# Completion tracking for the output stores of a hand-synchronised ViT block (patch embedding, attention, quantised FFN)

A Trainium2 kernel in raw Bass, reviewed for correctness before it was run.

## The reference

~~~python
import numpy as np
import jax
import jax.numpy as jnp
def _softmax(x, axis=-1):
    return jax.nn.softmax(x, axis=axis)
def _gelu(x):
    return jax.nn.gelu(x, approximate=True)
def _silu(x):
    return jax.nn.silu(x)
def _sigmoid(x):
    return jax.nn.sigmoid(x)
def _layernorm(x, axis=-1, eps=1e-05):
    m = jnp.mean(x, axis=axis, keepdims=True)
    v = jnp.var(x, axis=axis, keepdims=True)
    return (x - m) / jnp.sqrt(v + eps)
def _scatter_add(tgt, idx, src, axis=0):
    return tgt.at[idx].add(src)
def _segment_sum(src, seg, n):
    return jax.ops.segment_sum(src, seg, n)
kernel_name = 'mk_vit_tower_cls_d1_tok_img1024_r4_c936fc'
def setup_inputs(seed: int=0):
    np.random.seed(seed)
    _w = jnp.asarray
    def _rec_inputs():
        import jax
        import jax.numpy as jnp
        _rk = jax.random.key(seed)
        x = -0.000356955 + 1 * jax.random.normal(jax.random.fold_in(_rk, 1), (16, 3, 112, 112), jnp.float32)
        cls_tok = 0.02 * jax.random.normal(jax.random.fold_in(_rk, 5), (1, 1, 256), jnp.float32)
        return (x, cls_tok)
    x, cls_tok = _rec_inputs()
    def _L0_tok_setup():
        import jax, jax.numpy as jnp
        import numpy as np
        PH, PW = (16, 16)
        key = jax.random.key(seed)
        k1, k2 = jax.random.split(key)
        B, C, H, W_ = (128, 3, 224, 224)
        embed_dim = 256
        patch_dim = C * PH * PW
        x = jax.random.normal(k1, (B, C, H, W_), dtype=jnp.float32)
        W = jax.random.normal(k2, (embed_dim, patch_dim), dtype=jnp.float32) * 0.02
        b = jnp.zeros((embed_dim,), dtype=jnp.float32)
        return {'x': x, 'W': W, 'b': b}
    _L0_tok_all = _L0_tok_setup()
    _L0_tok_in = {k: v for k, v in _L0_tok_all.items() if k in ('W', 'b')}
    del _L0_tok_all
    def _L0_attn_setup():
        import math
        import jax, jax.numpy as jnp
        import numpy as np
        HEADS = 16
        key = jax.random.key(seed)
        k1, k2, k3, k4, k5 = jax.random.split(key, 5)
        B, S, D = (2, 512, 256)
        return {'x': jax.random.normal(k1, (B, S, D), dtype=jnp.float32), 'Wqkv': jax.random.normal(k2, (3 * D, D), dtype=jnp.float32) * (1.0 / math.sqrt(D)), 'bqkv': jax.random.normal(k3, (3 * D,), dtype=jnp.float32) * 0.02, 'Wo': jax.random.normal(k4, (D, D), dtype=jnp.float32) * (1.0 / math.sqrt(D)), 'bo': jax.random.normal(k5, (D,), dtype=jnp.float32) * 0.02}
    _L0_attn_all = _L0_attn_setup()
    _L0_attn_in = {k: v for k, v in _L0_attn_all.items() if k in ('Wqkv', 'bqkv', 'Wo', 'bo')}
    del _L0_attn_all
    def _L0_ffn_setup():
        import jax, jax.numpy as jnp
        import numpy as np
        EXP_W, MAN_W = (4, 3)
        EXP_MAC, MAN_MAC = (5, 10)
        B, S, D = (8, 512, 256)
        H = 4 * D
        def float_quantize(x, exp, man):
            bias = 2 ** (exp - 1) - 1
            min_exp = 1 - bias
            max_val = (2.0 - 2.0 ** (-man)) * 2.0 ** bias
            ax = jnp.abs(x)
            e = jnp.floor(jnp.log2(jnp.where(ax > 0, ax, 1.0)))
            e = jnp.maximum(e, float(min_exp))
            scale = jnp.exp2(e - man)
            q = jnp.round(x / scale) * scale
            q = jnp.where(jnp.abs(q) > max_val, jnp.sign(x) * jnp.inf, q)
            return jnp.where(ax == 0, x, q)
        key = jax.random.key(seed)
        k = jax.random.split(key, 5)
        return {'x': jax.random.normal(k[0], (B, S, D), dtype=jnp.float32), 'w1': jax.random.normal(k[1], (H, D), dtype=jnp.float32) * 0.02, 'b1': jax.random.normal(k[2], (H,), dtype=jnp.float32) * 0.02, 'w2': jax.random.normal(k[3], (D, H), dtype=jnp.float32) * 0.02, 'b2': jax.random.normal(k[4], (D,), dtype=jnp.float32) * 0.02}
    _L0_ffn_all = _L0_ffn_setup()
    _L0_ffn_in = {k: v for k, v in _L0_ffn_all.items() if k in ('w1', 'b1', 'w2', 'b2')}
    del _L0_ffn_all
    return {'x': x, 'cls_tok': cls_tok, 'L0_tok_W': _L0_tok_in['W'], 'L0_tok_b': _L0_tok_in['b'], 'L0_attn_Wqkv': _L0_attn_in['Wqkv'], 'L0_attn_bqkv': _L0_attn_in['bqkv'], 'L0_attn_Wo': _L0_attn_in['Wo'], 'L0_attn_bo': _L0_attn_in['bo'], 'L0_ffn_w1': _L0_ffn_in['w1'], 'L0_ffn_b1': _L0_ffn_in['b1'], 'L0_ffn_w2': _L0_ffn_in['w2'], 'L0_ffn_b2': _L0_ffn_in['b2']}
def reference(x, cls_tok, L0_tok_W, L0_tok_b, L0_attn_Wqkv, L0_attn_bqkv, L0_attn_Wo, L0_attn_bo, L0_ffn_w1, L0_ffn_b1, L0_ffn_w2, L0_ffn_b2):
    import jax
    import jax.numpy as jnp
    def _L0_tok_ref(x, W, b):
        import jax, jax.numpy as jnp
        import numpy as np
        PH, PW = (16, 16)
        B, C, H, Wd = x.shape
        nh, nw = (H // PH, Wd // PW)
        p = x.reshape(B, C, nh, PH, nw, PW).transpose(0, 2, 4, 1, 3, 5)
        p = p.reshape(B, nh * nw, C * PH * PW)
        return jnp.einsum('bnp,dp->bnd', p, W) + b
    def _L0_attn_ref(x, Wqkv, bqkv, Wo, bo):
        import math
        import jax, jax.numpy as jnp
        import numpy as np
        HEADS = 16
        B, S, D = x.shape
        H = HEADS
        hd = D // H
        qkv = x @ Wqkv.T + bqkv
        qkv = qkv.reshape(B, H, S, 3 * hd)
        q, k, v = jnp.split(qkv, 3, axis=-1)
        scores = jnp.einsum('bhsd,bhtd->bhst', q, k) * (1.0 / math.sqrt(hd))
        attn = jax.nn.softmax(scores, axis=-1)
        vals = jnp.einsum('bhst,bhtd->bhsd', attn, v)
        vals = vals.reshape(B, S, D)
        return vals @ Wo.T + bo
    def _L0_ffn_ref(x, w1, b1, w2, b2):
        import jax, jax.numpy as jnp
        import numpy as np
        EXP_W, MAN_W = (4, 3)
        EXP_MAC, MAN_MAC = (5, 10)
        B, S, D = (8, 512, 256)
        H = 4 * D
        def float_quantize(x, exp, man):
            bias = 2 ** (exp - 1) - 1
            min_exp = 1 - bias
            max_val = (2.0 - 2.0 ** (-man)) * 2.0 ** bias
            ax = jnp.abs(x)
            e = jnp.floor(jnp.log2(jnp.where(ax > 0, ax, 1.0)))
            e = jnp.maximum(e, float(min_exp))
            scale = jnp.exp2(e - man)
            q = jnp.round(x / scale) * scale
            q = jnp.where(jnp.abs(q) > max_val, jnp.sign(x) * jnp.inf, q)
            return jnp.where(ax == 0, x, q)
        h = jax.nn.relu(jnp.einsum('bsd,hd->bsh', x, w1) + b1)
        hq = float_quantize(h, EXP_W, MAN_W)
        wq = float_quantize(w2, EXP_W, MAN_W)
        bq = float_quantize(b2, EXP_MAC, MAN_MAC)
        out = jnp.einsum('bsh,dh->bsd', hq, wq) + bq
        out = float_quantize(out, EXP_MAC, MAN_MAC)
        return out
    h = _L0_tok_ref(x, L0_tok_W, L0_tok_b)
    h = jnp.concatenate([jnp.broadcast_to(cls_tok, (h.shape[0], 1, h.shape[2])), h], axis=1)
    h = h + _L0_attn_ref(_layernorm(h, axis=-1), L0_attn_Wqkv, L0_attn_bqkv, L0_attn_Wo, L0_attn_bo)
    h = h + _L0_ffn_ref(_layernorm(h, axis=-1), L0_ffn_w1, L0_ffn_b1, L0_ffn_w2, L0_ffn_b2)
    return h
_drawn_inputs = setup_inputs
def setup_inputs(seed=0):
    import zlib
    import numpy as np
    out = dict(_drawn_inputs(seed))
    spreads = {'L0_tok_b': (0.0, 0.1)}
    factors = {'L0_attn_bqkv': 3.516, 'L0_ffn_b1': 3.585}
    for name, (base, spread) in spreads.items():
        noise = np.random.default_rng([zlib.crc32(name.encode()), seed]).standard_normal(out[name].shape)
        drawn = base * np.exp(spread * noise) if base else spread * noise
        out[name] = jnp.asarray(drawn.astype(out[name].dtype))
    for name, factor in factors.items():
        out[name] = (out[name] * factor).astype(out[name].dtype)
    return out
~~~

## The kernel before

This version failed with a semaphore race:

~~~text
SemaphoreRace: Pool (I-2367) waits for semaphore $117 out_stored >= 16, which can be met by SP (I-81) (incremented it to 16) and also by SP (I-87) (incremented it to 64): on hardware the wait may pass after either.
~~~

~~~python
from contextlib import ExitStack
import concourse.bass as bass
from concourse import mybir
ALU = mybir.AluOpType
ACT = mybir.ActivationFunctionType
AX_X = mybir.AxisListType.X
F32 = mybir.dt.float32
F32R = mybir.dt.float32r
F16 = mybir.dt.float16
F8 = mybir.dt.float8e4
P = 128
IMAGES, TOKENS, D = 16, 50, 256
TILE = 2 * TOKENS
TILES = IMAGES * TOKENS // TILE
PATCH_DIM = 768
KP = PATCH_DIM // P
KD = D // P
HEADS, HD = 16, 16
CHUNK = 3 * HD
QKV = HEADS * CHUNK
QUADS, QTOK = 4, 25
ROWS = QTOK * HEADS
QH = ROWS // TOKENS
SLOT = 64
LEAD = SLOT - TOKENS
FF = 4 * D
KF = FF // P
HALF = TILES // 2
EPS = 1e-5
SCALE = float(HD) ** -0.5
XRING = 4
WCHUNKS = 3
BIASES = D + QKV + D + D
def build(nc, xt, wt, wqkvt, wot, w1t, w2t, b1t, bias_rows, constants, out):
    with ExitStack() as ctx:
        def sb(name, shape, dt=F32):
            return ctx.enter_context(nc.sbuf_tensor(name, shape, dt))
        def sem(name):
            return ctx.enter_context(nc.semaphore(name))
        def halves(name, shape):
            return sb(name + "_hi", shape, F32R), sb(name + "_lo", shape, F32R)
        x_sb = sb("x_sb", [P, XRING, KP, TILE])
        x_h = halves("x", [P, XRING, KP, TILE])
        stage_a = sb("stage_a", [P, KD * FF])
        stage_b = sb("stage_b", [P, KF * D])
        w_sb = stage_a[:, 0:KP * D].rearrange("p (k n) -> p k n", k=KP)
        w1_sb = stage_a[:, :].rearrange("p (k n) -> p k n", k=KD)
        wqkv_sb = stage_b[:, 0:KD * QKV].rearrange("p (k n) -> p k n", k=KD)
        w2_sb = stage_b[:, :].rearrange("p (k n) -> p k n", k=KF)
        wo_sb = sb("wo_sb", [P, KD, D])
        w_h = halves("w", [P, KP, D])
        wqkv_h = halves("wqkv", [P, KD, QKV])
        wo_h = halves("wo", [P, KD, D])
        w1_h = halves("w1", [P, KD, FF])
        w2_q = sb("w2_q", [P, KF, D], F8)
        b1_sb = sb("b1_sb", [P, KF])
        rows_sb = sb("rows_sb", [2, BIASES])
        const_sb = sb("const_sb", [P, 3 * P])
        ident = const_sb[:, 0:P]
        pick_cls = const_sb[0:2, P:P + TILE]
        pick_row0 = const_sb[0:2, 2 * P:3 * P]
        tok_add = sb("tok_add", [TILE, D])
        bqkv_sb = sb("bqkv_sb", [P, QKV])
        bo_sb = sb("bo_sb", [TILE, D])
        b2_q = sb("b2_q", [TILE, D], F16)
        minus_half = sb("minus_half", [TILE, 1])
        h0 = sb("h0", [TILE, 2, D])
        h0_bo = sb("h0_bo", [TILE, TILES, D])
        h1 = h0_bo
        stats = sb("stats", [TILE, 2, 2, 6])
        mv = sb("mv", [TILE, 2, 2, 2])
        var_eps = sb("var_eps", [TILE, 2, 2])
        rstd = sb("rstd", [TILE, 2, 2])
        xn = sb("xn", [TILE, 2, D])
        xn2 = sb("xn2", [TILE, 2, D])
        xnT_h = halves("xnT", [P, 2, KD, QUADS, 32])
        qkv_sb = sb("qkv_sb", [P, 2, QKV])
        qT = sb("qT", [P, 2, 512])
        kT = sb("kT", [P, 2, LEAD + 512])
        v_sb = sb("v_sb", [P, 2, 16, 32])
        shifted = sb("shifted", [P, 2, QH // 2, 2 * TOKENS])
        probs = sb("probs", [P, 2, QH // 2, P])
        probsT = sb("probsT", [P, 2, QH, TOKENS])
        att = sb("att", [P, 2, HEADS, 32])
        rsum = sb("rsum", [P, 2, HEADS])
        rmax = sb("rmax", [P, 2, QH])
        vals = sb("vals", [P, 2, HEADS, HD])
        valsT_h = halves("valsT", [P, 2, KD, QUADS, QTOK])
        xn2T_h = halves("xn2T", [P, KD, TILES, TILE])
        hq = sb("hq", [P, 2, KF, HALF, TILE], F8)
        ff16 = sb("ff16", [TILE, 2, D], F16)
        out_sb = sb("out_sb", [TILE, 4, D])
        psum = ctx.enter_context(nc.psum_tensor("psum", [P, 8, 512], F32))
        p_scores = psum[:, 0:2, :].rearrange("p b (g s) -> p b g s", s=SLOT)
        p_vT = psum[:, 2, :]
        p_probsT = psum[:, 2:4, :]
        p_turn2 = psum[:, 2, 0:KD * TILE]
        p_att = psum[:, 4, :]
        p_wide = psum[:, 5:7, :]
        p_valsT = psum[:, 7, 0:KD * P]
        p_proj = psum[0:TILE, 7, 0:D]
        p_ff2 = psum[0:TILE, 0:2, 0:D]
        def p_patch(t):
            return psum[0:TILE, {0: 5, 1: 7, 2: 4, 3: 7}.get(t, 5), 0:D]
        def p_turn1(t):
            return psum[:, 2 if t < 2 else 6, 0:KD * TILE]
        x_in = [sem(f"x_in{t}") for t in range(TILES)]
        w_in = [sem(f"w_in{c}") for c in range(WCHUNKS)]
        wqkv_in = sem("wqkv_in")
        wo_in = sem("wo_in")
        w1_in = sem("w1_in")
        w2_in = sem("w2_in")
        const_in = sem("const_in")
        b1_in = sem("b1_in")
        out_stored = sem("out_stored")
        pe_bias = sem("pe_bias")
        pe_patch = sem("pe_patch")
        pe_turn1 = sem("pe_turn1")
        pe_qkv = sem("pe_qkv")
        pe_vT = sem("pe_vT")
        pe_scores = sem("pe_scores")
        pe_probsT = sem("pe_probsT")
        pe_att_even = sem("pe_att_even")
        pe_att = sem("pe_att")
        pe_valsT = sem("pe_valsT")
        pe_proj = sem("pe_proj")
        pe_turn2 = sem("pe_turn2")
        pe_ff1 = sem("pe_ff1")
        pe_ff2 = sem("pe_ff2")
        dve_init = sem("dve_init")
        dve_bias = sem("dve_bias")
        w_lo_done = sem("w_lo_done")
        wqkv_lo_done = sem("wqkv_lo_done")
        x01_lo_done = sem("x01_lo_done")
        h0_done = sem("h0_done")
        stats1_done = sem("stats1_done")
        mv1_done = sem("mv1_done")
        xn_done = sem("xn_done")
        xnT_done = sem("xnT_done")
        qkv_done = sem("qkv_done")
        qT_done = sem("qT_done")
        kT_done = sem("kT_done")
        max_done = sem("max_done")
        shifted_done = sem("shifted_done")
        att_turned = sem("att_turned")
        rsum_done = sem("rsum_done")
        vals_done = sem("vals_done")
        valsT_done = sem("valsT_done")
        h1_done = sem("h1_done")
        stats2_done = sem("stats2_done")
        mv2_done = sem("mv2_done")
        xn2_done = sem("xn2_done")
        xn2T_done = sem("xn2T_done")
        ff16_done = sem("ff16_done")
        w_hi_done = sem("w_hi_done")
        wqkv_hi_done = sem("wqkv_hi_done")
        wo_hi_done = sem("wo_hi_done")
        w1_hi_done = sem("w1_hi_done")
        w2q_done = sem("w2q_done")
        x_hi_done = sem("x_hi_done")
        xnT_hi_done = sem("xnT_hi_done")
        v_done = sem("v_done")
        probs_done = sem("probs_done")
        probsT_done = sem("probsT_done")
        valsT_hi_done = sem("valsT_hi_done")
        xn2T_hi_done = sem("xn2T_hi_done")
        hq_done = sem("hq_done")
        pool_init = sem("pool_init")
        x_lo_done = sem("x_lo_done")
        wo_lo_done = sem("wo_lo_done")
        w1_lo_done = sem("w1_lo_done")
        eps1_done = sem("eps1_done")
        rstd1_done = sem("rstd1_done")
        h0bo_done = sem("h0bo_done")
        eps2_done = sem("eps2_done")
        rstd2_done = sem("rstd2_done")
        out_done = sem("out_done")
        ff1_order = [(h, m) for h in range(2) for m in range(KF)]
        ff1_at = {5: [0, 1], 6: [2, 3], 7: [4, 5], 8: [6, 7]}
        ff1_before = [sum(len(v) for i, v in ff1_at.items() if i < at) for at in range(TILES + 1)]
        block = ctx.enter_context(nc.Block())
        @block.sync
        def _(sp):
            def load_x(t):
                if t >= XRING:
                    sp.wait_ge(x_hi_done, t - XRING + 1)
                    if t - XRING < 2:
                        sp.wait_ge(x01_lo_done, t - XRING + 1)
                    else:
                        sp.wait_ge(x_lo_done, t - XRING - 1)
                sp.dma_start(x_sb[:, t % XRING], xt[t]).then_inc(x_in[t], 16)
            kc = KP // WCHUNKS
            sp.dma_start(rows_sb[:, :], bias_rows).then_inc(const_in, 16)
            sp.dma_start(const_sb[:, :], constants).then_inc(const_in, 16)
            load_x(0)
            for c in range(WCHUNKS):
                sp.dma_start(w_sb[:, c * kc:(c + 1) * kc, :], wt[:, c * kc:(c + 1) * kc, :]).then_inc(w_in[c], 16)
            load_x(1)
            sp.dma_start(wqkv_sb, wqkvt).then_inc(wqkv_in, 16)
            load_x(2)
            load_x(3)
            sp.dma_start(wo_sb[:, :, :], wot).then_inc(wo_in, 16)
            sp.dma_start(b1_sb[:, :], b1t).then_inc(b1_in, 16)
            load_x(4)
            load_x(5)
            sp.wait_ge(w_lo_done, WCHUNKS)
            sp.dma_start(w1_sb, w1t).then_inc(w1_in, 16)
            load_x(6)
            load_x(7)
            sp.wait_ge(wqkv_lo_done, 1)
            sp.dma_start(w2_sb, w2t).then_inc(w2_in, 16)
            for t in range(TILES):
                sp.wait_ge(out_done, t + 1)
                sp.dma_start(out[t * TILE:(t + 1) * TILE, :], out_sb[:, t % 4]).then_inc(out_stored, 16)
            sp.wait_ge(out_stored, 16 * TILES)
        @block.tensor
        def _(pe):
            def product(dst, lhsT, rhs, first, last):
                pe.matmul(dst, lhsT[0], rhs[0], start=first, stop=False)
                pe.matmul(dst, lhsT[0], rhs[1], start=False, stop=False)
                return pe.matmul(dst, lhsT[1], rhs[0], start=False, stop=last)
            def bias():
                pe.wait_ge(const_in, 32)
                a, b, c = D, D + QKV, D + QKV + D
                pe.matmul(psum[0:TILE, 2, 0:D], pick_cls, rows_sb[:, 0:a], start=True, stop=True)
                pe.matmul(psum[0:TILE, 2, D:2 * D], pick_row0[:, 0:TILE], rows_sb[:, b:c], start=True, stop=True)
                pe.matmul(psum[0:TILE, 3, 0:D], pick_row0[:, 0:TILE], rows_sb[:, c:c + D], start=True, stop=True)
                for n in range(2):
                    last = pe.matmul(p_wide[:, n, 0:QKV // 2], pick_row0,
                                     rows_sb[:, a + n * QKV // 2:a + (n + 1) * QKV // 2], start=True, stop=True)
                last.then_inc(pe_bias, 1)
            def patch(t, ks=range(KP)):
                if ks[0] == 0:
                    pe.wait_ge(x_hi_done, t + 1)
                    if t < 2:
                        pe.wait_ge(x01_lo_done, t + 1)
                    else:
                        pe.wait_ge(x_lo_done, t - 1)
                    if t == 0:
                        pe.wait_ge(dve_bias, 1)
                    elif t == 2:
                        pe.wait_ge(dve_init, 1)
                    elif t == 3:
                        pe.wait_ge(h0_done, 2)
                    elif t >= 4:
                        pe.wait_ge(qkv_done, t - 1)
                for k in ks:
                    if t == 0 and k % (KP // WCHUNKS) == 0:
                        pe.wait_ge(w_lo_done, k // (KP // WCHUNKS) + 1)
                    last = product(p_patch(t), [x[:, t % XRING, k, :] for x in x_h], [w[:, k, :] for w in w_h],
                                   k == 0, k == KP - 1)
                if ks[-1] == KP - 1:
                    last.then_inc(pe_patch, 1)
            def turn1(t):
                pe.wait_ge(xn_done, t + 1)
                if t == 1:
                    pe.wait_ge(xnT_done, 1)
                if t >= 2:
                    pe.wait_ge(qkv_done, t)
                for k in range(KD):
                    last = pe.transpose(p_turn1(t)[:, k * TILE:(k + 1) * TILE], xn[:, t % 2, k * P:(k + 1) * P],
                                        ident[0:TILE, 0:TILE])
                last.then_inc(pe_turn1, 1)
            def qkv(t):
                pe.wait_ge(xnT_done, t + 1)
                if t == 0:
                    pe.wait_ge(wqkv_lo_done, 1)
                    pe.wait_ge(h0_done, 1)
                if t >= 3:
                    pe.wait_ge(h0_done, min(TILES, t + 2))
                if t >= 1 and ff1_before[t - 1]:
                    pe.wait_ge(hq_done, ff1_before[t - 1])
                for n in range(2):
                    cols = slice(n * QKV // 2, (n + 1) * QKV // 2)
                    for k in range(KD):
                        last = product(p_wide[:, n, 0:QKV // 2],
                                       [x[:, t % 2, k].rearrange("p j n -> p (j n)") for x in xnT_h],
                                       [w[:, k, cols] for w in wqkv_h], k == 0, k == KD - 1)
                last.then_inc(pe_qkv, 1)
            def scores(t, b):
                pe.wait_ge(kT_done, t + 1)
                if t == 0:
                    pe.wait_ge(dve_init, 1)
                else:
                    pe.wait_ge(shifted_done, 2 * t - 1 + b)
                for g in range(QH):
                    for a in range(2):
                        j = 2 * b + a
                        last = pe.matmul(p_scores[64 * a:64 * a + TOKENS, b, g, 0:TOKENS],
                                         qT[32 * j:32 * j + HD, t % 2, TOKENS * g:TOKENS * (g + 1)],
                                         kT[32 * j:32 * j + HD, t % 2, LEAD + TOKENS * g:LEAD + TOKENS * (g + 1)],
                                         start=True, stop=True)
                last.then_inc(pe_scores, 1)
            def turn_v(t):
                if t == 0:
                    pe.wait_ge(xnT_done, 2)
                else:
                    pe.wait_ge(probsT_done, 2 * t - 1)
                if t >= 2:
                    pe.wait_ge(xn2T_done, t - 1)
                for i in range(QH // 2):
                    pair = kT[:, t % 2, 2 * TOKENS * i:2 * TOKENS * i + P]
                    last = pe.transpose(p_vT[:, i * P:(i + 1) * P], pair, ident)
                last.then_inc(pe_vT, 1)
            def turn_probs(t, b):
                pe.wait_ge(probs_done, 2 * t + b + 1)
                if b == 0:
                    pe.wait_ge(v_done, t + 1)
                elif t >= 1:
                    pe.wait_ge(probsT_done, 2 * t)
                for i in range(QH // 2):
                    last = pe.transpose(p_probsT[:, b, i * P:(i + 1) * P], probs[:, b, i, :], ident)
                last.then_inc(pe_probsT, 1)
            def attend(t, odd):
                if odd:
                    pe.wait_ge(pe_att_even, t + 1)
                else:
                    pe.wait_ge(v_done, t + 1)
                    pe.wait_ge(probsT_done, 2 * t + 2)
                    if t == 0:
                        pe.wait_ge(h0_done, 3)
                    else:
                        pe.wait_ge(att_turned, t)
                rows = slice(64, 64 + TOKENS) if odd else slice(0, 64)
                for i in range(QH // 2):
                    for j in range(QUADS):
                        g = 2 * i + odd
                        last = pe.matmul(p_att[32 * j:32 * j + 32, TOKENS * g:TOKENS * (g + 1)],
                                         v_sb[rows, t % 2, QUADS * i + j, :],
                                         probsT[rows, j // 2, 2 * i + j % 2, :], start=True, stop=True)
                last.then_inc(pe_att if odd else pe_att_even, 1)
            def turn_vals(t):
                pe.wait_ge(vals_done, t + 1)
                if t == 0:
                    pe.wait_ge(h0_done, 4)
                else:
                    pe.wait_ge(h1_done, t)
                for k in range(KD):
                    heads = vals[:, t % 2, 8 * k:8 * k + 8, :].rearrange("p c d -> p (c d)")
                    last = pe.transpose(p_valsT[:, k * P:(k + 1) * P], heads, ident)
                last.then_inc(pe_valsT, 1)
            def project(t):
                if t == 0:
                    pe.wait_ge(wo_lo_done, 1)
                pe.wait_ge(valsT_done, t + 1)
                for k in range(KD):
                    last = product(p_proj, [v[:, t % 2, k].rearrange("p j n -> p (j n)") for v in valsT_h],
                                   [w[:, k, :] for w in wo_h], k == 0, k == KD - 1)
                last.then_inc(pe_proj, 1)
            def turn2(t):
                pe.wait_ge(xn2_done, t + 1)
                pe.wait_ge(probsT_done, min(2 * t + 3, 2 * TILES - 1))
                if t >= 1:
                    pe.wait_ge(xn2T_done, t)
                for k in range(KD):
                    last = pe.transpose(p_turn2[:, k * TILE:(k + 1) * TILE], xn2[:, t % 2, k * P:(k + 1) * P],
                                        ident[0:TILE, 0:TILE])
                last.then_inc(pe_turn2, 1)
            def ff1(n, iteration):
                h, m = ff1_order[n]
                if n == 0:
                    pe.wait_ge(w1_lo_done, KD)
                pe.wait_ge(xn2T_done, HALF * (h + 1))
                pe.wait_ge(xnT_done, min(TILES, iteration + 3))
                pe.wait_ge(qkv_done, min(TILES, iteration + 2))
                if n >= 2:
                    pe.wait_ge(hq_done, n - 1)
                for k in range(KD):
                    last = product(p_wide[:, n % 2, 0:HALF * TILE], [w[:, k, m * P:(m + 1) * P] for w in w1_h],
                                   [x[:, k, HALF * h:HALF * (h + 1)].rearrange("p t n -> p (t n)") for x in xn2T_h],
                                   k == 0, k == KD - 1)
                last.then_inc(pe_ff1, 1)
            def ff2(t):
                pe.wait_ge(w2q_done, 1)
                pe.wait_ge(hq_done, KF * (t // HALF + 1))
                pe.wait_ge(shifted_done, 2 * TILES)
                if t >= 2:
                    pe.wait_ge(ff16_done, t - 1)
                for k in range(KF):
                    last = pe.matmul(p_ff2[:, t % 2], hq[:, t // HALF, k, t % HALF, :], w2_q[:, k, :],
                                     start=(k == 0), stop=(k == KF - 1))
                last.then_inc(pe_ff2, 1)
            bias()
            patch(0)
            patch(1)
            turn1(0)
            patch(2)
            qkv(0)
            turn1(1)
            patch(3)
            for i in range(TILES):
                ahead = i >= 1 and i + 3 < TILES
                scores(i, 0)
                if i >= 1:
                    turn_vals(i - 1)
                scores(i, 1)
                turn_v(i)
                if i + 1 < TILES:
                    qkv(i + 1)
                if i >= 1:
                    project(i - 1)
                turn_probs(i, 0)
                turn_probs(i, 1)
                if ahead:
                    patch(i + 3, range(0, KP // 2))
                attend(i, 0)
                if ahead:
                    patch(i + 3, range(KP // 2, KP))
                attend(i, 1)
                if i + 2 < TILES:
                    turn1(i + 2)
                if i >= 1:
                    turn2(i - 1)
                for n in ff1_at.get(i, []):
                    ff1(n, i)
            ff1(6, TILES)
            turn_vals(TILES - 1)
            ff1(7, TILES)
            project(TILES - 1)
            for t in range(HALF):
                ff2(t)
            turn2(TILES - 1)
            for m in range(KF):
                ff1(KF + m, TILES)
            for t in range(HALF, TILES):
                ff2(t)
        @block.vector
        def _(dve):
            dve.memset(psum[:, 0:2, :].rearrange("p b n -> p (b n)"), 0.0)
            dve.memset(p_att, 1.0).then_inc(dve_init, 1)
            def low(dst, src, hi):
                return dve.tensor_tensor(dst, src, hi, ALU.subtract)
            def low_x(t):
                dve.wait_ge(x_hi_done, t + 1)
                low(x_h[1][:, t], x_sb[:, t], x_h[0][:, t].bitcast(F32)).then_inc(x01_lo_done, 1)
            def low_w(c):
                kc = slice(c * (KP // WCHUNKS), (c + 1) * (KP // WCHUNKS))
                dve.wait_ge(w_hi_done, c + 1)
                low(w_h[1][:, kc], w_sb[:, kc], w_h[0][:, kc].bitcast(F32)).then_inc(w_lo_done, 1)
            def bias():
                dve.wait_ge(pe_bias, 1)
                dve.tensor_copy(tok_add[:, :], psum[0:TILE, 2, 0:D])
                dve.tensor_copy(bo_sb[:, :], psum[0:TILE, 2, D:2 * D])
                dve.tensor_copy(b2_q[:, :], psum[0:TILE, 3, 0:D])
                dve.tensor_copy(bqkv_sb[:, :].rearrange("p (n c) -> p n c", n=2),
                                p_wide[:, :, 0:QKV // 2]).then_inc(dve_bias, 1)
            def add_tokens(t):
                dve.wait_ge(pe_patch, t + 1)
                if t == 0:
                    dve.wait_ge(dve_bias, 1)
                if t >= 2:
                    dve.wait_ge(h0bo_done, t - 1)
                    dve.wait_ge(xn_done, t - 1)
                dve.tensor_tensor(h0[:, t % 2], p_patch(t), tok_add[:, :], ALU.add).then_inc(h0_done, 1)
                dve.wait_ge(h0_done, t + 1)
                if t >= 2:
                    dve.wait_ge(rstd1_done, t - 1)
                dve.bn_stats(stats[:, 0, t % 2], h0[:, t % 2]).then_inc(stats1_done, 1)
                dve.wait_ge(stats1_done, t + 1)
                dve.bn_aggr(mv[:, 0, t % 2], stats[:, 0, t % 2]).then_inc(mv1_done, 1)
            def normalise1(t):
                dve.wait_ge(rstd1_done, t + 1)
                if t >= 2:
                    dve.wait_ge(pe_turn1, t - 1)
                dve.tensor_scalar(xn[:, t % 2], h0[:, t % 2], mv[:, 0, t % 2, 0:1], rstd[:, 0, t % 2:t % 2 + 1],
                                  ALU.subtract, ALU.mult).then_inc(xn_done, 1)
            def low_turned1(t):
                dve.wait_ge(xnT_hi_done, t + 1)
                low(xnT_h[1][:, t % 2, :, :, 0:QTOK], p_turn1(t).rearrange("p (k j n) -> p k j n", k=KD, n=QTOK),
                    xnT_h[0][:, t % 2, :, :, 0:QTOK].bitcast(F32)).then_inc(xnT_done, 1)
            def add_bqkv(t):
                dve.wait_ge(pe_qkv, t + 1)
                if t >= 2:
                    dve.wait_ge(kT_done, t - 1)
                dve.tensor_tensor(qkv_sb[:, t % 2].rearrange("p (n c) -> p n c", n=2), p_wide[:, :, 0:QKV // 2],
                                  bqkv_sb[:, :].rearrange("p (n c) -> p n c", n=2), ALU.add).then_inc(qkv_done, 1)
            def turn_qk(t):
                dve.wait_ge(qkv_done, t + 1)
                if t >= 2:
                    dve.wait_ge(pe_scores, 2 * (t - 1))
                    dve.wait_ge(pe_vT, t - 1)
                by_chunk = qkv_sb[:, t % 2].rearrange("p (c e) -> p c e", e=CHUNK)
                dve.transpose(qT[:, t % 2].rearrange("p (n c) -> p c n", c=HEADS),
                              by_chunk[:, :, 0:32]).then_inc(qT_done, 1)
                dve.transpose(kT[:, t % 2, LEAD:].rearrange("p (n c) -> p c n", c=HEADS),
                              by_chunk[:, :, HD:HD + 32]).then_inc(kT_done, 1)
            def shift(t, b):
                n = 2 * t + b
                dve.wait_ge(pe_scores, n + 1)
                if n >= 2:
                    dve.wait_ge(shifted_done, n - 1)
                    dve.wait_ge(probs_done, n - 1)
                s = p_scores[:, b, :, 0:TOKENS]
                dve.reduce_max(rmax[:, b], s, AX_X).then_inc(max_done, 1)
                dve.wait_ge(max_done, n + 1)
                m = rmax[:, b, :].unsqueeze(2).to_broadcast([P, QH, TOKENS])
                dve.tensor_tensor(shifted[:, b].rearrange("p i (g s) -> p (i g) s", s=TOKENS), s, m,
                                  ALU.subtract).then_inc(shifted_done, 1)
            def divide(t):
                dve.wait_ge(pe_att, t + 1)
                if t >= 2:
                    dve.wait_ge(vals_done, t - 1)
                    dve.wait_ge(pe_valsT, t - 1)
                dve.transpose(att[:, t % 2], p_att.rearrange("p (n c) -> p c n", c=HEADS)).then_inc(att_turned, 1)
                dve.wait_ge(att_turned, t + 1)
                dve.reciprocal(rsum[:, t % 2], att[:, t % 2, :, HD]).then_inc(rsum_done, 1)
                dve.wait_ge(rsum_done, t + 1)
                r = rsum[:, t % 2, :].unsqueeze(2).to_broadcast([P, HEADS, HD])
                dve.tensor_tensor(vals[:, t % 2], att[:, t % 2, :, 0:HD], r, ALU.mult).then_inc(vals_done, 1)
            def low_vals(t):
                dve.wait_ge(valsT_hi_done, t + 1)
                turned = p_valsT.rearrange("p (k j n) -> p (k j) n", k=KD, n=32)[:, :, 0:QTOK]
                low(valsT_h[1][:, t % 2].rearrange("p k j n -> p (k j) n"), turned,
                    valsT_h[0][:, t % 2].rearrange("p k j n -> p (k j) n").bitcast(F32)).then_inc(valsT_done, 1)
            def add_attention(t):
                dve.wait_ge(pe_proj, t + 1)
                dve.wait_ge(h0bo_done, t + 1)
                dve.tensor_tensor(h1[:, t], p_proj, h0_bo[:, t], ALU.add).then_inc(h1_done, 1)
                dve.wait_ge(h1_done, t + 1)
                if t >= 2:
                    dve.wait_ge(rstd2_done, t - 1)
                dve.bn_stats(stats[:, 1, t % 2], h1[:, t]).then_inc(stats2_done, 1)
                dve.wait_ge(stats2_done, t + 1)
                if t >= 2:
                    dve.wait_ge(xn2_done, t - 1)
                dve.bn_aggr(mv[:, 1, t % 2], stats[:, 1, t % 2]).then_inc(mv2_done, 1)
            def normalise2(t):
                dve.wait_ge(rstd2_done, t + 1)
                if t >= 2:
                    dve.wait_ge(pe_turn2, t - 1)
                dve.tensor_scalar(xn2[:, t % 2], h1[:, t], mv[:, 1, t % 2, 0:1], rstd[:, 1, t % 2:t % 2 + 1],
                                  ALU.subtract, ALU.mult).then_inc(xn2_done, 1)
            def low_turned2(t):
                dve.wait_ge(xn2T_hi_done, t + 1)
                low(xn2T_h[1][:, :, t], p_turn2.rearrange("p (k n) -> p k n", k=KD),
                    xn2T_h[0][:, :, t].bitcast(F32)).then_inc(xn2T_done, 1)
            def round_out(t):
                dve.wait_ge(pe_ff2, t + 1)
                if t >= 2:
                    dve.wait_ge(out_done, t - 1)
                dve.tensor_tensor(ff16[:, t % 2], p_ff2[:, t % 2], b2_q[:, :], ALU.add).then_inc(ff16_done, 1)
            bias()
            low_x(0)
            for c in range(WCHUNKS):
                low_w(c)
            low_x(1)
            add_tokens(0)
            dve.wait_ge(wqkv_hi_done, 1)
            low(wqkv_h[1][:, :, :], wqkv_sb, wqkv_h[0][:, :, :].bitcast(F32)).then_inc(wqkv_lo_done, 1)
            normalise1(0)
            dve.wait_ge(pool_init, 2)
            low_turned1(0)
            add_tokens(1)
            normalise1(1)
            add_bqkv(0)
            turn_qk(0)
            for i in range(TILES):
                if i >= 1:
                    divide(i - 1)
                if i + 1 < TILES:
                    low_turned1(i + 1)
                if i >= 2:
                    low_turned2(i - 2)
                if i == 0:
                    add_tokens(2)
                shift(i, 0)
                if i >= 1:
                    low_vals(i - 1)
                if 2 <= i and i + 2 < TILES:
                    add_tokens(i + 2)
                shift(i, 1)
                if i + 1 < TILES:
                    add_bqkv(i + 1)
                if i >= 1:
                    add_attention(i - 1)
                if i + 1 < TILES:
                    turn_qk(i + 1)
                if i + 2 < TILES:
                    normalise1(i + 2)
                if i == 0:
                    add_tokens(3)
                if i >= 1:
                    normalise2(i - 1)
            divide(TILES - 1)
            low_turned2(TILES - 2)
            low_vals(TILES - 1)
            add_attention(TILES - 1)
            for t in range(3):
                round_out(t)
            normalise2(TILES - 1)
            round_out(3)
            low_turned2(TILES - 1)
            for t in range(HALF, TILES):
                round_out(t)
        @block.scalar
        def _(act):
            def high(dst, src):
                return act.activation(dst, src, ACT.Copy)
            def high_x(t):
                act.wait_ge(x_in[t], 16)
                if t >= XRING:
                    act.wait_ge(pe_patch, t - XRING + 1)
                high(x_h[0][:, t % XRING], x_sb[:, t % XRING]).then_inc(x_hi_done, 1)
            def high_turned1(t):
                act.wait_ge(pe_turn1, t + 1)
                if t == 0:
                    act.wait_ge(pool_init, 2)
                if t >= 2:
                    act.wait_ge(pe_qkv, t - 1)
                high(xnT_h[0][:, t % 2, :, :, 0:QTOK],
                     p_turn1(t).rearrange("p (k j n) -> p k j n", k=KD, n=QTOK)).then_inc(xnT_hi_done, 1)
            def copy_v(t):
                act.wait_ge(pe_vT, t + 1)
                if t == 0:
                    act.wait_ge(pool_init, 3)
                if t >= 2:
                    act.wait_ge(pe_att, t - 1)
                act.activation(v_sb[:, t % 2, :, 0:HD], p_vT.rearrange("p (u e) -> p u e", e=32)[:, :, HD:32],
                               ACT.Copy).then_inc(v_done, 1)
            def exponentials(t, b):
                n = 2 * t + b
                act.wait_ge(shifted_done, n + 1)
                if n >= 2:
                    act.wait_ge(pe_probsT, n - 1)
                act.activation(probs[:, b, :, LEAD:LEAD + 2 * TOKENS], shifted[:, b], ACT.Exp,
                               scale=SCALE).then_inc(probs_done, 1)
            def copy_probs(t, b):
                n = 2 * t + b
                act.wait_ge(pe_probsT, n + 1)
                if t >= 1:
                    act.wait_ge(pe_att, t)
                act.activation(probsT[:, b], p_probsT[:, b, :].rearrange("p (g s) -> p g s", s=SLOT)[:, :, 0:TOKENS],
                               ACT.Copy).then_inc(probsT_done, 1)
            def high_vals(t):
                act.wait_ge(pe_valsT, t + 1)
                if t >= 2:
                    act.wait_ge(pe_proj, t - 1)
                turned = p_valsT.rearrange("p (k j n) -> p (k j) n", k=KD, n=32)[:, :, 0:QTOK]
                high(valsT_h[0][:, t % 2].rearrange("p k j n -> p (k j) n"), turned).then_inc(valsT_hi_done, 1)
            def high_turned2(t):
                act.wait_ge(pe_turn2, t + 1)
                high(xn2T_h[0][:, :, t], p_turn2.rearrange("p (k n) -> p k n", k=KD)).then_inc(xn2T_hi_done, 1)
            def relu(n):
                h, m = ff1_order[n]
                if n == 0:
                    act.wait_ge(b1_in, 16)
                act.wait_ge(pe_ff1, n + 1)
                act.activation(hq[:, h, m].rearrange("p t n -> p (t n)"), p_wide[:, n % 2, 0:HALF * TILE], ACT.Relu,
                               bias=b1_sb[:, m:m + 1], saturate=False).then_inc(hq_done, 1)
            high_x(0)
            for c in range(WCHUNKS):
                kc = slice(c * (KP // WCHUNKS), (c + 1) * (KP // WCHUNKS))
                act.wait_ge(w_in[c], 16)
                high(w_h[0][:, kc], w_sb[:, kc]).then_inc(w_hi_done, 1)
            high_x(1)
            act.wait_ge(wqkv_in, 16)
            high(wqkv_h[0][:, :, :], wqkv_sb).then_inc(wqkv_hi_done, 1)
            high_x(2)
            high_turned1(0)
            high_x(3)
            high_turned1(1)
            act.wait_ge(wo_in, 16)
            high(wo_h[0][:, :, :], wo_sb[:, :, :]).then_inc(wo_hi_done, 1)
            for i in range(TILES):
                if i >= 1:
                    high_vals(i - 1)
                exponentials(i, 0)
                copy_v(i)
                if i + 4 < TILES:
                    high_x(i + 4)
                exponentials(i, 1)
                copy_probs(i, 0)
                copy_probs(i, 1)
                if i + 2 < TILES:
                    high_turned1(i + 2)
                if i >= 1:
                    high_turned2(i - 1)
                if 1 <= i <= KD:
                    k = i - 1
                    act.wait_ge(w1_in, 16)
                    high(w1_h[0][:, k], w1_sb[:, k]).then_inc(w1_hi_done, 1)
                if i == 3:
                    act.wait_ge(w2_in, 16)
                    act.activation(w2_q[:, :, :], w2_sb, ACT.Copy, saturate=False).then_inc(w2q_done, 1)
                for n in ff1_at.get(i, []):
                    relu(n)
            relu(6)
            high_vals(TILES - 1)
            relu(7)
            high_turned2(TILES - 1)
            for m in range(KF):
                relu(KF + m)
        @block.gpsimd
        def _(pool):
            pool.memset(minus_half[:, :], -0.5)
            pool.memset(v_sb[:, :, :, :], 0.0).then_inc(pool_init, 1)
            for x in xnT_h:
                pool.memset(x[:, :, :, :, :].bitcast(F32), 0.0)
            pool.memset(kT[:, :, 0:LEAD], 0.0)
            pool.memset(probs[:, :, :, :], 0.0).then_inc(pool_init, 1)
            pool.wait_ge(pool_init, 2)
            pool.memset(v_sb[:, :, :, HD:HD + 1], 1.0).then_inc(pool_init, 1)
            def low(dst, src, hi):
                return pool.tensor_tensor(dst, src, hi, ALU.subtract)
            def low_x(t):
                s = t % XRING
                pool.wait_ge(x_hi_done, t + 1)
                low(x_h[1][:, s], x_sb[:, s], x_h[0][:, s].bitcast(F32)).then_inc(x_lo_done, 1)
            def rstd_of(norm, t, mv_done, eps_done, rstd_done):
                pool.wait_ge(mv_done, t + 1)
                pool.tensor_scalar(var_eps[:, norm, t % 2:t % 2 + 1], mv[:, norm, t % 2, 1:2], EPS, 0.0,
                                   ALU.add, ALU.add).then_inc(eps_done, 1)
                pool.wait_ge(eps_done, t + 1)
                pool.tensor_tensor(rstd[:, norm, t % 2:t % 2 + 1], var_eps[:, norm, t % 2:t % 2 + 1],
                                   minus_half[:, :], ALU.pow).then_inc(rstd_done, 1)
            def norm1(t):
                if t >= 2:
                    pool.wait_ge(xn_done, t - 1)
                rstd_of(0, t, mv1_done, eps1_done, rstd1_done)
                if t == 0:
                    pool.wait_ge(dve_bias, 1)
                pool.tensor_tensor(h0_bo[:, t], h0[:, t % 2], bo_sb[:, :], ALU.add).then_inc(h0bo_done, 1)
            def norm2(t):
                if t >= 2:
                    pool.wait_ge(xn2_done, t - 1)
                rstd_of(1, t, mv2_done, eps2_done, rstd2_done)
            def finish(t):
                pool.wait_ge(ff16_done, t + 1)
                if t >= 4:
                    pool.wait_ge(out_stored, 16 * (t - 3))
                pool.tensor_tensor(out_sb[:, t % 4], ff16[:, t % 2], h1[:, t], ALU.add).then_inc(out_done, 1)
            norm1(0)
            low_x(2)
            norm1(1)
            low_x(3)
            pool.wait_ge(wo_hi_done, 1)
            low(wo_h[1][:, :, :], wo_sb[:, :, :], wo_h[0][:, :, :].bitcast(F32)).then_inc(wo_lo_done, 1)
            for i in range(TILES):
                if i + 2 < TILES:
                    norm1(i + 2)
                if i + 4 < TILES:
                    low_x(i + 4)
                if i >= 1:
                    norm2(i - 1)
                if 2 <= i <= KD + 1:
                    k = i - 2
                    pool.wait_ge(w1_hi_done, k + 1)
                    low(w1_h[1][:, k], w1_sb[:, k], w1_h[0][:, k].bitcast(F32)).then_inc(w1_lo_done, 1)
            norm2(TILES - 1)
            for t in range(TILES):
                finish(t)
def kernel(x, cls_tok, L0_tok_W, L0_tok_b, L0_attn_Wqkv, L0_attn_bqkv, L0_attn_Wo, L0_attn_bo,
           L0_ffn_w1, L0_ffn_b1, L0_ffn_w2, L0_ffn_b2):
    import numpy as np
    import concourse.bacc as bacc
    from concourse.bass_utils import run_bass_kernel_spmd as run
    def blocks(w):
        w = np.asarray(w)
        return np.ascontiguousarray(w.reshape(-1, P, w.shape[1]).transpose(1, 0, 2))
    side = np.asarray(x).shape[2] // 16
    cols = np.zeros((PATCH_DIM, IMAGES, TOKENS), np.float32)
    cols[:, :, 1:] = (np.asarray(x).reshape(IMAGES, 3, side, 16, side, 16).transpose(1, 3, 5, 0, 2, 4)
                      .reshape(PATCH_DIM, IMAGES, TOKENS - 1))
    rows = np.zeros((2, BIASES), np.float32)
    rows[0] = np.concatenate([np.asarray(cls_tok).reshape(-1), np.asarray(L0_attn_bqkv),
                              np.asarray(L0_attn_bo), np.asarray(L0_ffn_b2)])
    rows[1, 0:D] = np.asarray(L0_tok_b)
    constants = np.zeros((P, 3 * P), np.float32)
    constants[:, 0:P] = np.eye(P)
    constants[0, P:P + TILE:TOKENS] = 1
    constants[1, P:P + TILE] = 1
    constants[1, P:P + TILE:TOKENS] = 0
    constants[0, 2 * P:] = 1
    arrays = {
        "xt": np.ascontiguousarray(cols.reshape(KP, P, TILES, TILE).transpose(2, 1, 0, 3)),
        "wt": blocks(np.asarray(L0_tok_W).T),
        "wqkvt": blocks(np.asarray(L0_attn_Wqkv).T),
        "wot": blocks(np.asarray(L0_attn_Wo).T),
        "w1t": blocks(np.asarray(L0_ffn_w1).T),
        "w2t": blocks(np.asarray(L0_ffn_w2).T),
        "b1t": np.ascontiguousarray(np.asarray(L0_ffn_b1).reshape(KF, P).T),
        "bias_rows": rows,
        "constants": constants,
    }
    nc = bacc.Bacc("TRN2", target_bir_lowering=False, num_devices=1)
    args = [nc.dram_tensor(f"in_{n}", a.shape, F32, kind="ExternalInput").ap() for n, a in arrays.items()]
    out = nc.dram_tensor("out_0", (IMAGES * TOKENS, D), F32, kind="ExternalOutput").ap()
    build(nc, *args, out)
    r = run(nc, [{f"in_{n}": a for n, a in arrays.items()}], core_ids=[0])
    return r.results[0]["out_0"].reshape(IMAGES, TOKENS, D)
~~~

## The change

The kernel runs one ViT layer over eight 100-token tiles, with five engines synchronised by hand-placed semaphores. The final sums go through a four-slot ring, `out_sb`, which Pool fills and SP stores to DRAM. This revision gives each ring slot its own completion semaphore, so Pool refills a slot only after that slot's own store has landed. At the end SP waits for all four semaphores to reach their totals.

~~~diff
--- before.py
+++ after.py
@@ -111,9 +111,9 @@
         w1_in = sem("w1_in")
         w2_in = sem("w2_in")
         const_in = sem("const_in")
         b1_in = sem("b1_in")
-        out_stored = sem("out_stored")
+        out_stored = [sem(f"out_stored{s}") for s in range(4)]
         pe_bias = sem("pe_bias")
         pe_patch = sem("pe_patch")
         pe_turn1 = sem("pe_turn1")
         pe_qkv = sem("pe_qkv")
@@ -210,10 +210,11 @@
             sp.wait_ge(wqkv_lo_done, 1)
             sp.dma_start(w2_sb, w2t).then_inc(w2_in, 16)
             for t in range(TILES):
                 sp.wait_ge(out_done, t + 1)
-                sp.dma_start(out[t * TILE:(t + 1) * TILE, :], out_sb[:, t % 4]).then_inc(out_stored, 16)
-            sp.wait_ge(out_stored, 16 * TILES)
+                sp.dma_start(out[t * TILE:(t + 1) * TILE, :], out_sb[:, t % 4]).then_inc(out_stored[t % 4], 16)
+            for stored in out_stored:
+                sp.wait_ge(stored, 16 * (TILES // 4))
         @block.tensor
         def _(pe):
             def product(dst, lhsT, rhs, first, last):
                 pe.matmul(dst, lhsT[0], rhs[0], start=first, stop=False)
@@ -726,9 +727,9 @@
                 rstd_of(1, t, mv2_done, eps2_done, rstd2_done)
             def finish(t):
                 pool.wait_ge(ff16_done, t + 1)
                 if t >= 4:
-                    pool.wait_ge(out_stored, 16 * (t - 3))
+                    pool.wait_ge(out_stored[t % 4], 16)
                 pool.tensor_tensor(out_sb[:, t % 4], ff16[:, t % 2], h1[:, t], ALU.add).then_inc(out_done, 1)
             norm1(0)
             low_x(2)
             norm1(1)
~~~

## The check

The check is the build for the chip, then a run in the instruction-level simulator with its race detector on. The run must end, and the outputs must be finite and agree with the reference within bounds. The ways it can end:

A. it passes
B. a data race: two accesses to the same memory (SBUF, PSUM or DRAM) that nothing orders, a PSUM bank conflict among them
C. a semaphore race: a wait that different increments can meet, or an increment or clear that is not ordered with a wait and can change what the wait sees
D. deadlock or hang: instructions wait on each other for ever, whether the build finds the cycle, the simulator stops, or the run times out
E. NaN or inf turns up in an output or on the way
F. wrong values: finite, but they differ from the reference by more than the check allows
G. a read of memory that was never written or still holds another tile's data, or an access out of bounds
H. the build refuses the kernel: no space, an operand or instruction that the hardware rules do not allow, or a check of the builder such as low-precision accumulation
I. the chip stops the program with an error

## The review, before the run

**Output ring, the changed area.**
- `finish(t)` writes `out_sb[:, t % 4]` and increments `out_done`. SP waits `out_done >= t + 1` before it stores tile t.
- Semaphore s now receives exactly two stores, t = s (to 16) and t = s + 4 (to 32).
- Pool's `pool.wait_ge(out_stored[t % 4], 16)` runs for t = 4..7. Store s + 4 needs `out_done >= s + 5`, which `finish(s + 4)` raises only after that wait. The increment to 32 therefore cannot meet the wait for 16.
- The final waits are for `16 * (TILES // 4)` = 32. Store s + 4 is ordered behind store s through Pool, so only the last increment reaches 32.
- The Trainium skill's DMA page, "DMA: Bandwidth & Descriptors", advises one semaphore per in-flight slot, and that is now the shape.
- The three extra semaphores bring the total to 83.

**Other multi-increment waits.** `const_in` takes two loads, and its only wait is for the full 32. `x_in` and `w_in` have one semaphore per transfer. Every compute semaphore has a single incrementing engine, working in order.

**Tail.** `round_out(t)` waits `out_done >= t - 1` before it reuses `ff16[:, t % 2]`. `ff2(t)` waits `ff16_done >= t - 1` before it reuses bank t % 2. `finish` reads `h1[:, t]`; DVE had waited `h1_done` before producing `ff16`, so that read is ordered. Pool runs `norm2(7)` before `finish(0)`, and DVE runs `add_attention(7)` before `round_out(0)`. No cycle appears.

**PSUM banks.** The Trainium skill's PSUM page says two engines on one bank and quadrant collide, even when both only read.
- Bank 2: `turn_v(t)` waits `probsT_done >= 2t - 1` and `xn2T_done >= t - 1`. `turn2(i-1)` waits `probsT_done >= 2i + 1`. Every ACT high read precedes the DVE low read through a `*_hi_done` semaphore.
- Banks 5 and 6: `patch(i+3)` waits `qkv_done >= i + 2`, and `qkv(i+2)` waits `h0_done >= i + 4`. `ff1` waits `xnT_done`, `qkv_done` and `hq_done >= n - 1`. `qkv(7)` waits `hq_done >= 2`.
- Bank 7: `turn_vals(t)` waits `h1_done >= t`, and `project` waits `valsT_done`.
- Bank 4: `attend` waits `h0_done >= 3` and then `att_turned`. The odd pass waits `pe_att_even`, which keeps the two row tiles apart.

**Deadlock.** The tightest place is `ff1(0)` in iteration 5. It needs `low_turned1(7)` from DVE iteration 6, which needs `turn1(7)`, `attend(5, 1)` and `turn2(4)`. All three precede `ff1(0)` on PE, so it proceeds. The old report names increments up to 64 at Pool's late wait, which suggests the run had come this far.

**Uninitialised reads.**
- Score rows 50–63 and 114–127 come from the zero memset of banks 0 and 1.
- Columns 400–511 of `p_att` hold 1.0, so the reciprocal is finite.
- `kT` lead columns, `probs` borders, the `xnT` padding and the `v_sb` ones column are set by Pool behind `pool_init`.

**Layout.** The reference reshapes without a transpose, so a head is 50 consecutive (token, chunk) rows. A quad of 25 tokens × 16 chunks gives 400 rows, or 8 heads. The columns `LEAD + 50g` pair up as keys at rows 14–63 and 64–113 after the turn. `probsT[rows, j // 2, 2 * i + j % 2]` matches (b, a) for quad j. The last `kT` window ends at 428, inside 526.

**Numerics.** The hi/lo F32R products keep three terms. F8 with maximum 240 and step 2^-9 near zero matches `float_quantize(4, 3)`, and F16 matches (5, 10). A rare rounding flip in `hq` moves an output by roughly 1e-3.

**Least trusted place.** The final agreement deserves the least trust, because FP8 rounding flips are compared with a reference that has fp32 error of its own. The old report says nothing about values.

A 90%, B 3%, C 2%, D 1%, E 0.5%, F 2.5%, G 0.5%, H 0.3%, I 0.2%

Forecast: A

## The result

The version passed the check.

## Why

The pair of versions decides the main point. The two listings differ only in how completed stores are counted, and the earlier report named exactly that place: a wait for `out_stored >= 16` that could be met by the increment to 16 and also by the one to 64. With the change the whole run passes.

**Why the old count was ambiguous.** Pool reaches `finish(4)` after `finish(0)` to `finish(3)`. By then SP may have issued all four stores, none of them ordered against another. Sixteen units on one shared semaphore did not say which store they came from.

The Trainium skill's page "DMA: Bandwidth & Descriptors" makes this concrete. A hardware-generated DMA over 100 partitions uses 10 engines, and the sequencer adds the missing 6 at once. If these stores split that way, four in flight give 24 before any byte has landed. That case was not run.

**Why the new count is unique.** Semaphore s receives only stores s and s + 4, through `.then_inc(out_stored[t % 4], 16)`. The second store waits `sp.wait_ge(out_done, t + 1)` with t = s + 4. That value comes only from `finish(s + 4)`, which comes after `pool.wait_ge(out_stored[t % 4], 16)`. So the only increment that can satisfy the wait is that of store s, the last reader of the slot about to be overwritten.

**The end of the kernel.** SP waits for `16 * (TILES // 4)`, which is 32, on each of four semaphores. Two stores per semaphore give exactly 32, and the second cannot be issued until the first has landed.

**Slips that would have broken it (not run).**
- Keeping the old target `16 * (t - 3)` on the new list would ask for 32 in `finish(5)`. In code order, Pool's wait in `finish(5)` comes first. SP's store 5 sits behind the `out_done` increment of that same `finish(5)`, and it alone could bring semaphore 1 from 16 to 32. The two would wait for each other for ever.
- Two semaphores indexed `t % 2` would again put two stores in flight on one counter, and a wait for 16 that either store can meet is the reported race in a smaller form.
- A final wait for 16 instead of 32 could be met before the last four stores had landed.

**Unchanged places that carry risk.**
- Bank 5 is shared by `patch(i + 3)` and the QKV product. `patch` waits `qkv_done` at t - 1, and `qkv(t)` waits `h0_done` at `min(TILES, t + 2)`.
- Inside the main loop bank 2 is shared by three kinds of transpose (before it, also by `turn1(0)` and `turn1(1)`). `turn_v` waits `probsT_done` at 2t - 1 and `xn2T_done` at t - 1. `turn2` waits `probsT_done` at `min(2 * t + 3, 2 * TILES - 1)`.
- The two row halves of `attend` write bank 4, and `pe.wait_ge(pe_att_even, t + 1)` separates them.
- `ff16` has two slots. `round_out` waits `out_done` at t - 1, so Pool has read a slot before Vector rewrites it.

**What the evidence does not settle.** The old report had counted four stores, so the attention loop and the first half of the FFN had run. It says nothing about the stores of the last four tiles or about values. The pass covers both, but it gives no error figure, so the margin against the bounds is unknown. Nor does it show each wait to be necessary, since no run leaves one out.

## On a chip

A pass in the simulator leaves the margin on the values open: the F32R hi/lo split, the table-based `ACT.Exp` and the FP8 rounding of `hq` could differ slightly on silicon. The skill page on ScalarE measures exp as not fp32-exact; nothing shown settles F32R. On ordering, the code together with the DMA page's counting rule supports the new waits, because only one store per semaphore is ever in flight, but no chip run is shown.

## The review in hindsight

The forecast was right. The deciding step was to follow the loop through both engines: "Store s + 4 needs `out_done >= s + 5`, which `finish(s + 4)` raises only after that wait." It proves that the increment to 32 cannot meet the wait for 16, which is the kind of ambiguity the old report named.

The count of 83 semaphores is correct, and so is the final total of 32.

One link in the deadlock paragraph is loose. It lists `turn2(4)` among the things `ff1(0)` needs. But `low_turned1(7)` comes ahead of `low_turned2(4)` on DVE, as `high_turned1(7)` does of `high_turned2(4)` on ACT, and the wait of `ff1(0)` itself is `pe.wait_ge(xn2T_done, HALF * (h + 1))`, which is 4 for h = 0, so it needs `low_turned2(3)` and hence `turn2(3)`, one iteration earlier on PE. `turn2(4)` merely precedes `ff1(0)`. The conclusion stands.

The remark about the old report was also used with care: four counted stores show how far that run had come, and the review did not read them as evidence about values.

## What to carry to other kernels

When several DMAs can be in flight, give each ring slot its own semaphore, as the DMA page advises; one running total does not say which transfer has landed. When one counter is split into several, recompute every target, including the final wait: here the per-slot target became a constant 16, because each slot is refilled only once, and the total 32. Then show that a slot's next DMA cannot be issued until the wait for the previous one has passed, by following the wait, the refill and the store through both engines.
